# A change to a kernel

A Trainium2 kernel in raw Bass. Each change is traced through the code before it is run; then its result is given, and at the end why.

## The inputs

From the reference program:

~~~python
kernel_name = 'mk_adj_preln_d1_adj_r2_0ad647'
_drawn_inputs = setup_inputs
def setup_inputs(seed: int=0):
    np.random.seed(seed)
    _w = jnp.asarray
    def _rec_inputs():
        import jax
        import jax.numpy as jnp
        _gk = jax.random.key(seed)
        x = 7.22e-05 + 1 * jax.random.normal(jax.random.fold_in(_gk, 1), (64, 128, 1024), jnp.float32)
        _a = jax.random.bernoulli(jax.random.fold_in(_gk, 2), 0.0625, (128, 128))
        _a = jnp.logical_or(_a, jnp.swapaxes(_a, -1, -2))
        _a = jnp.logical_or(_a, jnp.eye(128, dtype=bool))
        _af = _a.astype(jnp.float32)
        _af = _af * jax.random.uniform(jax.random.fold_in(_gk, 3), (128, 128), jnp.float32, 0.05, 0.27663)
        adj = _af
        return (x, adj)
    x, adj = _rec_inputs()
    def _L0_gnn_setup():
        import jax, jax.numpy as jnp
        import numpy as np
        N, B, T = (1024, 16, 128)
        key = jax.random.key(seed)
        k1, k2, k3, k4 = jax.random.split(key, 4)
        x = jax.random.normal(k1, (B, T, N), dtype=jnp.float32)
        weight = jax.random.normal(k2, (T, T), dtype=jnp.float32) * (1.0 / np.sqrt(T))
        bias = jax.random.normal(k3, (T,), dtype=jnp.float32) * 0.01
        u = jax.random.uniform(k4, (N * N, 2), dtype=jnp.float32, minval=1e-06, maxval=1.0 - 1e-06)
        gumbel = -jnp.log(-jnp.log(u))
        return {'x': x, 'weight': weight, 'bias': bias, 'gumbel': gumbel}
    _L0_gnn_all = _L0_gnn_setup()
    _L0_gnn_in = {k: v for k, v in _L0_gnn_all.items() if k in ('bias', 'gumbel')}
    del _L0_gnn_all
    return {'x': x, 'adj': adj, 'L0_gnn_bias': _L0_gnn_in['bias'], 'L0_gnn_gumbel': _L0_gnn_in['gumbel']}
def setup_inputs(seed=0):
    import zlib
    import numpy as np
    out = dict(_drawn_inputs(seed))
    spreads = {}
    factors = {'L0_gnn_bias': 8.0, 'L0_gnn_gumbel': 12.466}
    for name, (base, spread) in spreads.items():
        noise = np.random.default_rng([zlib.crc32(name.encode()), seed]).standard_normal(out[name].shape)
        drawn = base * np.exp(spread * noise) if base else spread * noise
        out[name] = jnp.asarray(drawn.astype(out[name].dtype))
    for name, factor in factors.items():
        out[name] = (out[name] * factor).astype(out[name].dtype)
    return out
~~~

## The kernel

This version passes the check below. Parts that the changes do not touch are left out, as marked.

~~~python
from contextlib import ExitStack
import concourse.bass as bass
from concourse import mybir
FP32 = mybir.dt.float32
BF16 = mybir.dt.bfloat16
FP16 = mybir.dt.float16
ALU = mybir.AluOpType
ACT = mybir.ActivationFunctionType
AX_X = mybir.AxisListType.X
def gnn_kernel(nc, x, weight, bias, gumbel, out):
    B, T, N = x.shape
    C = N // 128
    HALF = 512
    QUARTER = 256
    PAIRS = B // 2
    EPS = 1e-5
    GROUP = 4
    ROUNDS = PAIRS // GROUP
    KEPT = 2 * ROUNDS
    XPAIRS = 8
    FOURS = XPAIRS // 2
    HPAIRS = 4
    LATE = 2
    QUADS = PAIRS // 2
    SPILLED = [0, 2] + list(range(GROUP, PAIRS - GROUP, GROUP))
    AHEAD = [1, 3]
    LATE_PAIRS = [PAIRS - 2, PAIRS - 1]
    ORDER = (LATE_PAIRS + AHEAD + SPILLED
# ... lines 29 to 39 stand in the diff
    gum = gumbel.rearrange("(c p d) k -> c p (d k)", c=C, p=128)
    bias_col = bias.rearrange("(p a) -> p a", a=1)
    ctx = ExitStack()
    with ctx:
        def sb(name, shape, dt=FP32):
            return ctx.enter_context(nc.sbuf_tensor(name, shape, dt))
        def sem(name):
            return ctx.enter_context(nc.semaphore(name))
        ident = sb("ident", [128, 128])
        identb = sb("identb", [128, 128], BF16)
        identh = sb("identh", [128, 128], FP16)
        ones = sb("ones", [128, 128])
        w_sb = sb("w_sb", [128, T])
# ... lines 53 to 59 left out
        node = sb("node", [128, 10, C])
# ... lines 61 to 65 left out
        xin = view(main, 0, XPAIRS * 2 * N).rearrange("p (s b n) -> p s b n", s=XPAIRS, b=2)
        h1 = view(main, 16 * N, HPAIRS * 2 * N).rearrange("p (s b n) -> p s b n", s=HPAIRS, b=2)
        dmax_diag = view(main, 26 * N + QUARTER, 128)
        early = view(main, 12 * N, 2 * N).rearrange("p (s k n) -> p s k n", s=2, k=4)
        hsum = view(main, 24 * N, N)
        wide = view(main, 25 * N, N)
        columns = hsum
        kept = view(bmem, 0, KEPT * N).rearrange("p (k n) -> p k n", k=KEPT)
        above = view(bmem, 0, C * N).rearrange("p (c n) -> p c n", c=C)
        graph = above
        adj = view(main, 4 * N, 4 * N).bitcast(BF16).rearrange("p (c n) -> p c n", c=C)
        nmask = view(main, 8 * N, 4 * N).bitcast(BF16).rearrange("p (c n) -> p c n", c=C)
        GSLOTS = 4
        gin = view(bmem, 16 * N + HALF, GSLOTS * 2 * N).rearrange("p (s n k) -> p s n k", s=GSLOTS, k=2)
        right = view(main, 12 * N, 2 * N).bitcast(FP16)
        KC = C // 2
        FROM = [max(i + 1, KC) for i in range(C)]
        RIGHT = [128 * sum(C - FROM[j] for j in range(i)) for i in range(C)]
        factor = view(main, 0, 8 * N).rearrange("p (s b n) -> p s b n", s=2, b=4)
        xres = view(main, 8 * N, XSLOTS * 2 * N).rearrange("p (s b n) -> p s b n", s=XSLOTS, b=2)
        hbuf = view(main, 14 * N, HSLOTS * N).rearrange("p (s n) -> p s n", s=HSLOTS)
        sum1 = view(main, 17 * N, N).rearrange("p (b n) -> p b n", b=2)
        sum2 = view(main, 18 * N, N).rearrange("p (b n) -> p b n", b=2)
        ring = view(main, 19 * N, RING * N).rearrange("p (s k n) -> p s k n", s=RING, k=4)
        u_keep = view(main, 22 * N, 7 * QUARTER)
# ... lines 91 to 97 stand in the diff
        def rows_cols(tile, i, j):
            return tile[:, 2 * i:2 * i + 2, QUARTER * j:QUARTER * (j + 1)]
        def blocks(tile):
            return {(i, j): rows_cols(tile, i, j) for i in range(2) for j in range(2)}
        def extra(k, n):
            return view(bmem, 8 * N + k * HALF, n * HALF)
        def four_rows(k):
            return extra(k, 4).rearrange("p (c n) -> p c n", c=KC)
        B11, B21 = blocks(graph[:, 0:KC, 0:HALF]), blocks(graph[:, KC:C, 0:HALF])
        B12, B22 = blocks(graph[:, 0:KC, HALF:N]), blocks(graph[:, KC:C, HALF:N])
        T1, T2, T4 = blocks(four_rows(0)), blocks(four_rows(4)), blocks(four_rows(8))
        T3 = B12
# ... lines 110 to 117 left out
        def a_block(quad, i, j):
            return factor[:, quad % 2, 2 * i:2 * i + 2, HALF * j:HALF * (j + 1)]
# ... lines 120 to 123 left out
        def sums_of(quad, slot):
            n = 7 * quad + slot
            home = early[:, EARLY.index(n)] if n in EARLY else ring[:, n % RING]
            return tuple(home[:, k, :] for k in range(4))
        XBANK, YBANK, ZBANK, WBANK = 0, 3, 6, 7
        ON_Y = (False, False, True, True, False, True, False)
        FRESH = (0, 4)
        def piece(slot, b):
            if b == 3:
                return ps[:, ZBANK, QUARTER * ON_Y[slot]:QUARTER * ON_Y[slot] + QUARTER]
            return ps[:, (YBANK if ON_Y[slot] else XBANK) + b, :]
# ... lines 135 to 176 left out
        s_adj = sem("s_adj")
        s_tr = sem("s_tr")
        s_sym = sem("s_sym")
        s_nm = sem("s_nm")
        s_cnt = sem("s_cnt")
        s_pmax = sem("s_pmax")
        s_gmax = sem("s_gmax")
        s_every = sem("s_every")
        s_maxed = sem("s_maxed")
        s_com = sem("s_com")
        s_right = sem("s_right")
# ... lines 188 to 202 stand in the diff
        s_relu = sem("s_relu")
        s_chunk = sem("s_chunk")
        s_weighed = sem("s_weighed")
        s_outer = sem("s_outer")
        s_comb = sem("s_comb")
        s_prod = sem("s_prod")
        s_zero = sem("s_zero")
        s_ycopy = sem("s_ycopy")
        s_ukeep = sem("s_ukeep")
        s_vkeep = sem("s_vkeep")
        s_first2 = sem("s_first2")
# ... lines 214 to 221 left out
        def wait(eng, s, value):
            if not isinstance(value, int) or value > 0:
                eng.wait_ge(s, value)
# ... lines 225 to 230 left out
            body(0)
            with eng.Fori(1, count) as r:
                body(r)
        def blk(j):
            return slice(128 * j, 128 * j + 128)
        def half(j):
            return slice(HALF * j, HALF * j + HALF)
        def squares(i, c0, c1):
            return bank((0, 2, 6, 4, 0, 2, 4, 0)[i], 2)[:, c0:c1]
        def first_col(i):
            return 0 if i < KC else 128 * i
# ... lines 242 to 251 stand in the diff
                sp.wait_ge(s_kept, 2 * g + 2)
                sp.dma_start(spill[g, :, :], kept[:, 2 * g:2 * g + 2, :].rearrange("p k n -> p (k n)")
                             ).then_inc(s_spill[g], 16)
            for p in range(PAIRS):
                if p >= XPAIRS:
                    sp.wait_ge(s_h, 2 * (p - XPAIRS) + 2)
                if p < SINGLE:
                    sp.dma_start(xin[:, p, 0, :], x[2 * p, :, :]).then_inc(s_x_first[p], 16)
                    sp.dma_start(xin[:, p, 1, :], x[2 * p + 1, :, :]).then_inc(s_x[p], 16)
                    if p == SINGLE - 1:
                        sp.dma_start(w_sb[:, :], weight).then_inc(s_in, 16)
                        sp.dma_start(bias_sb[:, :], bias_col).then_inc(s_in, 16)
                else:
                    sp.dma_start(xin[:, p % XPAIRS, :, :], x[2 * p:2 * p + 2, :, :].rearrange("b t n -> t b n")
                                 ).then_inc(s_x[p % XPAIRS], 16)
            def load_gumbel(i):
                sp.dma_start(gin[:, i % GSLOTS, :, :].rearrange("p n k -> p (n k)"), gum[i, :, :]
                             ).then_inc(s_g[i % GSLOTS], 16)
            for i in range(0, GSLOTS, 2):
                load_gumbel(i)
                load_gumbel(i + 1)
                spill_group(i)
                spill_group(i + 1)
            for i in range(GSLOTS, C):
                sp.wait_ge(s_above, i - GSLOTS + 1)
                load_gumbel(i)
            for g in range(GSLOTS, KEPT // 2):
                spill_group(g)
# ... lines 280 to 285 stand in the diff
                    sp.wait_ge(s_st[i % XSLOTS], 16 * (i // XSLOTS))
                sp.dma_start(xres[:, i % XSLOTS, :, :],
                             x[2 * ORDER[i]:2 * ORDER[i] + 2, :, :].rearrange("b t n -> t b n")
                             ).then_inc(s_res[i % XSLOTS], 16)
            def columns_of(tile, b0, b1, j):
                return tile[b0:b1, :, half(j)].rearrange("b t n -> t b n")
            def store_last():
                i, quad = PAIRS - 1, QUADS - 1
                to = out[2 * ORDER[i]:2 * ORDER[i] + 2, :, :]
                sp.wait_ge(s_low, 16 * quad + 16)
                sp.dma_start(columns_of(to, 0, 2, 1), result(quad, 1, 1)).then_inc(s_st[i % XSLOTS], 16)
                sp.wait_ge(s_end, 6)
                sp.dma_start(columns_of(to, 0, 1, 0), result(quad, 1, 0)[:, 0:1, :]).then_inc(s_st[i % XSLOTS], 16)
                sp.wait_ge(s_end, 8)
                sp.dma_start(columns_of(to, 1, 2, 0), result(quad, 1, 0)[:, 1:2, :]).then_inc(s_st[i % XSLOTS], 16)
            def store(i):
                quad = i // 2
                if i % 2:
                    sp.wait_ge(s_low, 16 * quad + 16)
                else:
                    sp.wait_ge(s_pool, 8 * quad + 8)
                sp.dma_start(out[2 * ORDER[i]:2 * ORDER[i] + 2, :, :].rearrange("b t n -> t b n"),
                             xres[:, i % XSLOTS, :, :]).then_inc(s_st[i % XSLOTS], 16)
            sp.wait_ge(s_sum, 2)
            for j in range(HSLOTS):
                load_h(j)
            sp.wait_ge(s_bits, 1)
            load_res(0)
# ... lines 314 to 339 stand in the diff
            store(PAIRS - 2)
            store_last()
            for k in range(XSLOTS):
                sp.wait_ge(s_st[k], 16 * (len(range(k, PAIRS, XSLOTS)) + (2 if k == (PAIRS - 1) % XSLOTS else 0)))
        @block.gpsimd
        def _(pool):
            pool.memset(ones[:, :], 1.0).then_inc(s_const, 1)
            pool.memset(eps_sb[:, :], EPS / 4).then_inc(s_const, 1)
            pool.memset(hsum[:, :], 0.0).then_inc(s_const, 1)
            pool.wait_ge(s_const, 3)
            pool.affine_select(out=ident[:, :], in_=ones[:, :], compare_op=ALU.is_equal, fill=0.0, base=0,
                               pattern=[[-1, 128]], channel_multiplier=1).then_inc(s_const, 1)
            pool.wait_ge(s_const, 4)
            pool.tensor_copy(identb[:, :], ident[:, :]).then_inc(s_const, 1)
            pool.tensor_copy(identh[:, :], ident[:, :]).then_inc(s_const, 1)
            def add_even(r):
                for k in range(XPAIRS):
                    pair = r * XPAIRS + k
                    pool.wait_ge(s_h, pair * 2 + 1)
                    wait(pool, s_even, pair)
                    pool.tensor_tensor(hsum[:, :], hsum[:, :], h1[:, k % HPAIRS, 0, :], ALU.add).then_inc(s_even, 1)
            rounds(pool, PAIRS // XPAIRS, add_even)
            pool.wait_ge(s_unit, 2)
            for i in range(GSLOTS, C):
                pool.wait_ge(s_spill[i // 2], 16)
# ... lines 365 to 371 stand in the diff
                pool.tensor_tensor(wide[:, :], graph[:, 0, :] if i == 1 else wide[:, :], graph[:, i, :], ALU.add
                                   ).then_inc(s_colsum, 1)
            def add(out_, in_, count):
                pool.tensor_tensor(out_, out_, in_, ALU.add).then_inc(s_pool, 1)
                return count + 1
            def finish_here(quad, j):
                y = result(quad, 0, j)
                n = 8 * quad + 4 * j
                if n:
                    pool.wait_ge(s_pool, n)
                pool.wait_ge(s_first2, 4 * quad + 2 * j + 2)
# ... lines 383 to 390 left out
            for quad in range(QUADS):
# ... lines 392 to 394 left out
        def _(act):
            act.wait_ge(s_const, 2)
            act.activation(dmax[:, 3:4], eps_sb[:, :], ACT.Sqrt)
            def std(g, turn, b0=0, b1=4):
                act.wait_ge(s_mv, turn + 1)
                act.activation(half_std[:, g % 2, b0:b1], mv[:, g % 2, b0:b1, 1], ACT.Sqrt, bias=eps_sb[:, :],
                               scale=0.25).then_inc(s_std, 1)
            def relu(k, pair, four, both_of=(0, 1)):
                act.wait_ge(s_row, four + 1)
                wait(act, s_even, pair - HPAIRS + 1)
                wait(act, s_odd, pair - HPAIRS + 1)
# ... lines 406 to 409 left out
            def first(r):
                start = isinstance(r, int) and r == 0
                end = isinstance(r, int) and r > 0
                for g in range(FOURS):
# ... lines 414 to 425 left out
                    elif not start and g % 2 == 0:
                        keep(r * 2 + g // 2, 0)
                        keep(r * 2 + g // 2, 1)
            def keep(g, b):
                n = g * 2 + b
                act.wait_ge(s_hw, n + 1)
                act.activation(kept[:, bass.ds(n, 1), :], bank(2 + 2 * b, 2).rearrange("p (a n) -> p a n", a=1),
                               ACT.Copy).then_inc(s_kept, 1)
# ... lines 434 to 438 left out
            for f in range(2):
                act.wait_ge(s_sum, f + 1)
                act.activation(wide[:, half(f)], hsum[:, half(f)], ACT.Square, scale=1.0 / B).then_inc(s_sq, 1)
            def keep_late(n, first_bank):
                act.wait_ge(s_late_hw, n + 1)
                act.activation(factor[:, 0, n, :], bank(first_bank, 2), ACT.Copy).then_inc(s_late, 1)
            keep_late(0, 2)
            act.wait_ge(s_guard, 1)
            act.activation(node[:, 1, :], node[:, 0, :], ACT.Sqrt).then_inc(s_root, 1)
            keep_late(1, 4)
            keep_late(2, 0)
            def relu_of(j):
                at, n = j % HSLOTS, STREAM[j]
                act.wait_ge(s_hload[at], 16 * (j // HSLOTS + 1))
                act.activation(hbuf[:, at, :], hbuf[:, at, :], ACT.Relu, bias=shift[:, n:n + 1],
                               scale=rstd[:, n:n + 1]).then_inc(s_relu, 1)
            keep_late(3, 0)
            def count(i):
# ... lines 457 to 459 left out
                act.activation(hsum[:, :], nmask[:, i, :], ACT.Copy, accum_out=node[:, 6, i:i + 1]
# ... lines 461 to 463 left out
            def square_right(i):
                if i < C - 1:
                    act.wait_ge(s_right, i + 1)
                act.activation(squares(i, first_col(i), N), squares(i, first_col(i), N), ACT.Square).then_inc(s_csq, 1)
            def square_left(i, j0, j1):
                act.wait_ge(s_left, i - KC + 1)
                act.activation(squares(i, 128 * j0, 128 * j1), turned(i)[:, 128 * j0:128 * j1], ACT.Square
                               ).then_inc(s_lsq, 1)
            for i in range(C):
                act.wait_ge(s_com, i + 1)
                if i < C - 1:
                    act.activation(right[:, RIGHT[i]:RIGHT[i + 1]], squares(i, 128 * FROM[i], N), ACT.Copy
                                   ).then_inc(s_right, 1)
                if i == C - 1:
                    square_left(i, 0, KC)
                    square_left(i, KC, i)
                elif i >= KC:
                    square_left(i, 0, i)
                square_right(i)
            relu_of(0)
            relu_of(1)
            act.wait_ge(s_guard, 2)
            act.activation(node[:, 1, :], node[:, 0, :], ACT.Sqrt).then_inc(s_root, 1)
            def move(to, from_, bias, s):
                if bias:
                    act.activation(to[:, 0:QUARTER], from_[:, 0:QUARTER], ACT.Identity, bias=bias_sb[:, :])
                    act.activation(to[:, QUARTER:HALF], from_[:, QUARTER:HALF], ACT.Copy).then_inc(s, 1)
# ... lines 491 to 504 stand in the diff
                act.wait_ge(s_rep, 3 + f)
                act.activation(columns[:, half(f)], ps[:, 1 + f, :], ACT.Copy).then_inc(s_repc, 1)
            weigh(0, AFTER)
            def copy_y(quad, b):
                act.wait_ge(s_prod, done(quad, 0, b))
                if quad == 0:
                    act.wait_ge(s_bits, 1)
                elif b:
                    act.wait_ge(s_fin, 8 * quad - 8 + (8, 6, 5)[b - 1])
                else:
                    act.wait_ge(s_first2, 4 * quad)
                move(piece(2, b), piece(0, b), False, s_ycopy)
            def keep_first_two(quad, slot, before):
                act.wait_ge(s_prod, done(quad, slot, 0))
                if before > 0:
                    act.wait_ge(s_pool, before)
                source = piece(slot, 0)
                act.activation(first_two[:, 0:QUARTER], source[:, 0:QUARTER], ACT.Identity, bias=bias_sb[:, :]
                               ).then_inc(s_first2, 1)
                act.activation(first_two[:, QUARTER:HALF], source[:, QUARTER:HALF], ACT.Copy).then_inc(s_first2, 1)
            def keep_bank(quad, slot, b, to, before, s):
                act.wait_ge(s_prod, done(quad, slot, b))
                if b == 0 and before > 0:
                    act.wait_ge(s_low, before)
# ... lines 529 to 534 stand in the diff
                weigh(quad, (1, 1))
                keep_first_two(quad, 1, 8 * quad)
                weigh(quad, (1, 3))
                for b in range(4):
                    keep_bank(quad, 2, b, u_keep, 16 * quad, s_ukeep)
                    weigh(quad, (2, b))
                for b in range(4):
                    keep_bank(quad, 3, b, v_keep, 16 * quad - 8, s_vkeep)
                    weigh(quad, (3, b))
                weigh(quad, (4, 1))
                weigh(quad, (5, 1))
                keep_first_two(quad, 5, 8 * quad + 4)
                weigh(quad, (6, 1))
        @block.vector
        def _(dve):
# ... lines 550 to 553 left out
            def aggregate(g, b0=0, b1=4):
                for b in range(b0, b1):
                    last = dve.bn_aggr(mv[:, g % 2, b, :], stats[:, g % 2, b, :])
                last.then_inc(s_mv, 1)
            def invert(g, turn, b0=0, b1=4):
                half, _, _, inv, *_ = rows(g, b0, b1)
                dve.wait_ge(s_std, turn + 1)
                dve.reciprocal(inv, half).then_inc(s_inv, 1)
            def quotient(g, turn, b0=0, b1=4):
                _, quot, _, inv, _, var = rows(g, b0, b1)
                dve.wait_ge(s_inv, turn + 1)
                dve.scalar_tensor_tensor(out=quot, in0=var, scalar=EPS, in1=inv, op0=ALU.add, op1=ALU.mult
                                         ).then_inc(s_quot, 1)
            def newton(g, turn, b0=0, b1=4):
                half, quot, std_, *_ = rows(g, b0, b1)
                dve.wait_ge(s_quot, turn + 1)
                dve.scalar_tensor_tensor(out=std_, in0=quot, scalar=0.25, in1=half, op0=ALU.mult, op1=ALU.add
                                         ).then_inc(s_newton, 1)
            def batches(turn, b0, b1):
                if b0:
                    return slice(B - 4 + b0, B - 4 + b1)
                return slice(turn * 4, turn * 4 + b1) if isinstance(turn, int) else bass.ds(turn * 4, 4)
            def set_rstd(g, turn, b0=0, b1=4):
                dve.wait_ge(s_newton, turn + 1)
                _, _, std_, again, *_ = rows(g, b0, b1)
                dve.reciprocal(rstd[:, batches(turn, b0, b1)], std_).then_inc(s_rstd, 1)
                dve.reciprocal(again, std_).then_inc(s_rstd, 1)
            def set_shift(g, turn, b0=0, b1=4):
                _, _, _, again, mean, _ = rows(g, b0, b1)
                dve.wait_ge(s_rstd, turn * 2 + 2)
                dve.scalar_tensor_tensor(out=shift[:, batches(turn, b0, b1)], in0=mean, scalar=-1.0, in1=again,
                                         op0=ALU.mult, op1=ALU.mult).then_inc(s_row, 1)
            def whole_chain(g, turn, b0=0, b1=4):
                invert(g, turn, b0, b1)
                quotient(g, turn, b0, b1)
                newton(g, turn, b0, b1)
                set_rstd(g, turn, b0, b1)
                set_shift(g, turn, b0, b1)
            def first(r):
                start = isinstance(r, int) and r == 0
                end = isinstance(r, int) and r > 0
                for g in range(FOURS):
# ... lines 596 to 598 left out
                    def long_step(c):
# ... lines 600 to 602 left out
                        elif f == b == 0:
                            dve.wait_ge(s_x[k], (r + 1) * 16)
                        return dve.bn_stats(stats[:, g % 2, c // 2, 6 * f:6 * f + 6], xin[:, k, b, half(f)])
                    if at_once:
# ... lines 607 to 610 left out
                        for c in range(1, 7):
# ... lines 612 to 616 left out
                            elif end and g == FOURS - 1 and c == 3:
# ... lines 618 to 649 left out
            def step(ins):
                chain[0] += 1
                ins.then_inc(s_dve, 1)
                dve.wait_ge(s_dve, chain[0])
            def inverse_root(n, scale):
                dve.wait_ge(s_root, n)
                step(dve.reciprocal(node[:, 2, :], node[:, 1, :]))
                step(dve.tensor_tensor(node[:, 3, :], node[:, 2, :], node[:, 2, :], ALU.mult))
                step(dve.tensor_tensor(node[:, 4, :], node[:, 3, :], node[:, 0, :], ALU.mult))
                step(dve.tensor_scalar(node[:, 3, :], node[:, 4, :], -0.5, 1.5, ALU.mult, ALU.add))
                step(dve.scalar_tensor_tensor(out=node[:, 5, :], in0=node[:, 3, :], scalar=scale, in1=node[:, 2, :],
                                              op0=ALU.mult, op1=ALU.mult))
            def diagonal():
                for j in range(C):
                    dve.tensor_scalar(wide[:, blk(j)], ident[:, :], node[:, 5, j:j + 1], None, ALU.mult
                                      ).then_inc(s_diag, 1)
            def threshold(i):
                dve.wait_ge(s_spill[i // 2], 16)
# ... lines 668 to 672 left out
            for f in range(2):
                dve.wait_ge(s_last_half if f == 0 else s_odd, PAIRS if f else 1)
                dve.tensor_tensor(hsum[:, half(f)], ps[:, f, :], hsum[:, half(f)], ALU.add).then_inc(s_sum, 1)
            threshold(1)
            threshold(2)
            dve.wait_ge(s_col, 1)
            dve.tensor_scalar(node[:, 0, :], ps[:, 6, 0:C], 1e-24, None, ALU.max).then_inc(s_guard, 1)
            inverse_root(1, 1.0 / B)
            diagonal()
            for f in range(2):
                dve.wait_ge(s_rep, f + 1)
                dve.tensor_tensor(hsum[:, half(f)], ps[:, 6 + f, :], hsum[:, half(f)], ALU.mult).then_inc(s_unit, 1)
            threshold(3)
            def ready(quad, whole, j):
                if quad == 0:
# ... lines 688 to 695 stand in the diff
                dve.tensor_tensor(sum1, a21, a22, ALU.add).then_inc(s_outer, 1)
                dve.tensor_tensor(a21, a11, a21, ALU.subtract).then_inc(s_outer, 1)
                dve.wait_ge(s_outer, 4 * quad + 1)
                dve.tensor_tensor(sum2, sum1, a11, ALU.subtract).then_inc(s_outer, 1)
            def outer_last(quad):
                dve.wait_ge(s_prod, done(quad, 2, 3))
                dve.tensor_tensor(sum2, a_block(quad, 0, 1), sum2, ALU.subtract).then_inc(s_outer, 1)
            def inner_sum(quad, slot, k):
                n = 7 * quad + slot
                q = stationary(quad, slot)
                s1, s2, s3, s4 = sums_of(quad, slot)
                if k == 0:
# ... lines 708 to 711 left out
                    elif slot in (2, 4):
                        dve.wait_ge(s_outer, 4 * quad + 3)
                    elif slot == 5:
                        dve.wait_ge(s_outer, 4 * quad + 4)
                    dve.tensor_tensor(s1, q[1, 0], q[1, 1], ALU.add).then_inc(s_comb, 1)
                elif k == 1:
                    dve.tensor_tensor(s3, q[0, 0], q[1, 0], ALU.subtract).then_inc(s_comb, 1)
                elif k == 2:
# ... lines 720 to 724 left out
            def inner_sums(quad, slot):
                for k in range(4):
                    inner_sum(quad, slot, k)
            for i in range(C):
# ... lines 729 to 733 left out
                dve.tensor_tensor(adj[:, i, :], bank(PSUM3[i % 3], 2), above[:, i, :], ALU.is_gt).then_inc(s_adj, 1)
            dve.wait_ge(s_late_hw, 2 * LATE)
            for i in range(C):
                dve.wait_ge(s_tr, i + 1)
                dve.tensor_tensor(nmask[:, i, :], ps[:, 4 + i % 2, :].bitcast(BF16), adj[:, i, :], ALU.max
                                  ).then_inc(s_sym, 1)
                dve.wait_ge(s_sym, i + 1)
                dve.tensor_tensor(nmask[:, i, blk(i)], nmask[:, i, blk(i)], identb[:, :], ALU.max).then_inc(s_nm, 1)
                inner_sum(0, i // 4, i % 4)
            outer_sums(0)
            dve.wait_ge(s_cnt, C)
            dve.reduce_max(dmax[:, 0:1], node[:, 6, :], AX_X).then_inc(s_pmax, 1)
            dve.wait_ge(s_pmax, 1)
            dve.tensor_scalar(dmax_diag[:, :], ident[:, :], dmax[:, 0:1], None, ALU.mult).then_inc(s_gmax, 1)
            for i in range(C):
                for f in range(1 if i < C - 1 else 2):
                    cols = slice(0, N) if i < C - 1 else half(f)
                    if i >= KC:
# ... lines 752 to 769 stand in the diff
            dve.wait_ge(s_col, 2)
# ... lines 771 to 777 stand in the diff
            diagonal()
            dve.wait_ge(s_bits, 1)
            dve.memset(piece(0, 3), 0.0).then_inc(s_zero, 1)
            dve.wait_ge(s_rows, 1)
            made = [0]
            def scaled(i, f):
                dve.scalar_tensor_tensor(out=graph[:, i, half(f)], in0=graph[:, i, half(f)],
                                         scalar=node[:, 9, i:i + 1], in1=columns[:, half(f)],
                                         op0=ALU.mult, op1=ALU.mult).then_inc(s_scaled, 1)
                made[0] += 1
            def minus(to, a, b, after):
# ... lines 789 to 801 left out
            for i in range(KC):
                scaled(i, 0)
            for g in range(GSLOTS, KEPT // 2):
                dve.wait_ge(s_spill[g], 16)
            inner_of(0)
            for i in range(KC, C):
# ... lines 808 to 820 left out
            def prepare(slot):
                if slot == 3:
                    inner_of(3)
                elif slot == 4:
# ... lines 825 to 828 left out
                elif slot == 5:
                    inner_of(5)
                elif slot == 6:
# ... lines 832 to 879 left out
            def finish_last():
                quad = QUADS - 1
# ... lines 882 to 904 left out
            for quad in range(QUADS):
                if quad:
                    outer_sums(quad)
                    inner_sums(quad, 2)
# ... lines 909 to 911 left out
                if quad:
                    inner_sums(quad, 3)
# ... lines 914 to 916 left out
                if quad:
                    inner_sums(quad, 4)
# ... lines 919 to 921 left out
                inner_sums(quad, 5)
                if quad == 0:
                    prepare(6)
                inner_sums(quad, 6)
                if quad == QUADS - 1:
                    finish_kept(quad, 0, u_keep, s_ukeep, 16 * quad)
                add_kept(quad, 4, v_keep, s_vkeep, s_g22)
                if quad + 1 < QUADS:
                    inner_sums(quad + 1, 0)
                finish_kept(quad, 1, v_keep, s_g22, 16 * quad + (0 if quad + 1 < QUADS else 8))
                finish(quad, 1)
                if quad + 1 < QUADS:
# ... lines 934 to 936 left out
                    inner_sums(quad + 1, 1)
            finish_last()
        @block.tensor
        def _(pe):
            pe.wait_ge(s_const, 6)
            pe.wait_ge(s_in, 32)
            def times_weight(h, first_bank):
                for c in range(C):
                    last = pe.matmul(ps[:, first_bank + c // 4, blk(c % 4)], h[:, blk(c)], w_sb[:, :],
                                     start=True, stop=True)
                return last
# ... lines 948 to 950 left out
            def first(r):
                start = isinstance(r, int) and r == 0
                end = isinstance(r, int) and r > 0
                def keep_product(k, b, n):
                    n = n if start else r * 4 + 2 + n
                    wait(pe, s_kept, n - 1)
                    times_weight(h1[:, k % HPAIRS, b, :], 2 + 2 * b).then_inc(s_hw, 1)
                for k in range(XPAIRS):
                    pair = r * XPAIRS + k
                    pe.wait_ge(s_h, pair * 2 + 2)
                    for f in range(2):
                        last = pe.matmul(ps[:, f, :], ident[:, :], h1[:, k % HPAIRS, 1, half(f)],
                                         start=start and k == 0, stop=True, skip_group_check=True)
                        if end and k == XPAIRS - 1 and f == 0:
                            last.then_inc(s_last_half, 1)
                    last.then_inc(s_odd, 1)
# ... lines 967 to 969 left out
                    elif start and k in (3, 5):
                        keep_product(k - 1, 0, k - 1)
                        keep_product(k - 1, 1, k)
                    elif not start and k < 2:
                        keep_product(0, k, k)
                    elif not start and not end and k in (4, 5):
                        keep_product(4, k - 4, k - 2)
                    elif end and k == XPAIRS - 2:
                        pe.wait_ge(s_kept, KEPT)
                        late_times_weight(0, 2)
            rounds_to_last(pe, PAIRS // XPAIRS, first)
            def column_sums(b):
                for j in range(C):
                    if j % KC == 0:
                        pe.wait_ge(s_sq, j // KC + 1)
                    last = pe.matmul(ps[:, b, j:j + 1], wide[:, blk(j)], ones[:, 0:1], start=True, stop=True)
                last.then_inc(s_col, 1)
            def replicate(first_bank, before):
                for j in range(C):
                    pe.wait_ge(s_diag, before + j + 1)
                    last = pe.matmul(ps[:, first_bank + j // 4, blk(j % 4)], ones[:, :], wide[:, blk(j)],
                                     start=True, stop=True)
                    if j % 4 == 3:
                        last.then_inc(s_rep, 1)
# ... lines 994 to 997 left out
            for i in range(C):
# ... lines 999 to 1002 left out
                for f in range(2):
                    if i == 0:
                        pe.wait_ge(s_unit, f + 1)
                    last = pe.matmul(ps[:, PSUM3[i % 3] + f, :], hsum[:, blk(i)], hsum[:, half(f)],
                                     start=True, stop=True)
                last.then_inc(s_dot, 1)
# ... lines 1009 to 1011 left out
            def transposes(i):
                if i >= 2:
                    pe.wait_ge(s_sym, i - 1)
                for j in range(C):
                    last = pe.transpose(ps[:, 4 + i % 2, :].bitcast(BF16)[:, blk(j)], adj[:, j, blk(i)], identb[:, :])
                last.then_inc(s_tr, 1)
            def common(i, k):
                for f in range(2):
                    cols = slice(max(first_col(i), HALF * f), HALF * (f + 1))
                    if cols.start < cols.stop:
                        last = pe.matmul(squares(i, cols.start, cols.stop), nmask[:, k, blk(i)], nmask[:, k, cols],
                                         start=k == 0, stop=k == C - 1)
                if k == C - 1:
                    last.then_inc(s_com, 1)
            def left(i):
                if i >= KC + 2:
                    pe.wait_ge(s_lsq, i - KC - 1)
                else:
                    pe.wait_ge(s_edge, 3)
                pe.wait_ge(s_right, i)
                for j in range(i):
                    at = RIGHT[j] + 128 * (i - FROM[j])
                    last = pe.transpose(turned(i)[:, blk(j)], right[:, at:at + 128], identh[:, :])
                last.then_inc(s_left, 1)
# ... lines 1036 to 1048 left out
            full(2)
            pe.wait_ge(s_sym, C)
            full(3)
            pe.wait_ge(s_edge, 1)
            full(4)
            pe.wait_ge(s_edge, 2)
            full(5)
            left(4)
            left(5)
            pe.wait_ge(s_edge, 4)
            full(6)
            left(6)
# ... lines 1061 to 1077 stand in the diff
            pe.wait_ge(s_maxed, 1)
            for b in range(YBANK + 1, WBANK):
# ... lines 1080 to 1095 stand in the diff
            weigh(0, AFTER)
            pe.wait_ge(s_repc, 2)
            def free(quad, slot, b):
                if b == 3:
                    if slot == 0:
                        pe.wait_ge(s_zero, 2 * quad + 1)
                    elif slot == 1:
                        pe.wait_ge(s_ycopy, 4 * quad + 4)
                    elif slot == 2:
                        pe.wait_ge(s_zero, 2 * quad + 2)
                    elif slot == 3:
                        pe.wait_ge(s_ukeep, 4 * quad + 4)
                    elif slot == 4:
                        pe.wait_ge(s_vkeep, 4 * quad + 4)
                    elif slot == 5:
                        pe.wait_ge(s_g22, 4 * quad + 4)
                    elif slot == 6:
                        pe.wait_ge(s_fin, 8 * quad + 5)
# ... lines 1114 to 1119 stand in the diff
                    pe.wait_ge(s_ukeep, 4 * quad + b + 1)
# ... lines 1121 to 1126 stand in the diff
                    pe.wait_ge(s_vkeep, 4 * quad + b + 1)
                elif slot == 6:
                    pe.wait_ge(s_g22, 4 * quad + b + 1)
            for quad in range(QUADS):
                for slot in range(7):
                    n = 7 * quad + slot
                    q = stationary(quad, slot)
                    s1, s2, s3, s4 = sums_of(quad, slot)
                    moving = MOVING[slot]
                    t1, t2, t3, t4 = inner[slot]
                    pe.wait_ge(s_comb, 4 * n + 4)
                    if quad == 0:
                        pe.wait_ge(s_inner, slot + 1)
                    for b, parts in enumerate((((q[0, 0], moving[0, 0]), (s2, t2)),
# ... lines 1141 to 1144 left out
                        for e, (left_, right_) in enumerate(parts):
                            for c in range(2):
                                last = pe.matmul(piece(slot, b)[:, QUARTER * e:QUARTER * (e + 1)], left_[:, blk(c)],
                                                 right_[:, c, :], start=slot in FRESH and b < 3 and e == c == 0,
                                                 stop=c == 1, skip_group_check=True)
                        last.then_inc(s_prod, 1)
                        weigh(quad, (slot, b))
_INS = ["x", "adj", "L0_gnn_bias", "L0_gnn_gumbel"]
def kernel(**inputs):
# ... lines 1154 to 1159 left out
    for name in _INS:
        a = _np.ascontiguousarray(inputs[name])
        arrays[f"in_{name}"] = a
        args.append(nc.dram_tensor(f"in_{name}", a.shape, _mybir.dt.from_np(a.dtype), kind="ExternalInput").ap())
    shape = arrays["in_x"].shape
    args.append(nc.dram_tensor("out_0", shape, FP32, kind="ExternalOutput").ap())
# ... lines 1166 to 1168 left out
~~~

## The check

Each version is built for the chip and then run in the instruction-level simulator with its race detector on. The run must end, and the outputs must be finite and agree with the reference within bounds. A version can fail by a data race, a semaphore race, a deadlock, NaN or inf, wrong values, a read of memory that it has not written, or a refusal by the build. The simulator fills memory that was never written with NaN and refuses most reads of bytes that still belong to an earlier tile. The race detector takes semaphore waits and drains, with what follows from them, as order. Queue order serves between TensorE's matmuls and transposes, except in the row-tile case below; on another engine it does not order a compute instruction's write after an earlier compute instruction's read, whatever the distance. It also counts as data races, when nothing orders them, two engines on one PSUM bank and 32-partition quadrant, reads included; two matmuls from different row tiles of one tiling mode into one bank and quadrant; and two Pool instructions in which different Q7 cores both read or both write the same 16 partitions, the cores being counted from each operand's start partition. A wait on an engine's compute instruction covers its earlier compute instructions. Most reads of SBUF or PSUM bytes last written under another tensor's name are refused, padding included.

## Change 1, to the kernel above

~~~diff
--- before.py
+++ after.py
@@ -29,11 +29,14 @@
              + [p for p in range(PAIRS) if p not in LATE_PAIRS + AHEAD + SPILLED])
     LOADED = range(2, 2 + len(SPILLED) // 2)
     WEIGHED = [1, *range(2 + len(SPILLED) // 2, QUADS)]
-    TURN = {quad: turn for turn, quad in enumerate(WEIGHED)}
+    EXTRA = WEIGHED[1]
     STREAM = [2 * p + b for quad in WEIGHED for p in ORDER[2 * quad:2 * quad + 2] for b in range(2)]
     BEFORE, AFTER = (-1, 0), (-1, 1)
-    FIRST_CHUNKS = (BEFORE, AFTER, AFTER, AFTER, (1, 3), (1, 3), (1, 3), (1, 3))
+    FIRST_CHUNKS = (BEFORE,) * 2 + (AFTER,) * 4 + ((1, 3),) * 6
     CHUNKS = ((0, 1), (1, 1), (2, 1), (3, 1), (3, 3), (4, 1), (5, 1), (6, 1))
+    PLACES = {quad: FIRST_CHUNKS if quad == 0 else CHUNKS[::2] if quad + 1 == EXTRA else CHUNKS
+              for quad in range(QUADS - 1) if quad + 1 in WEIGHED}
+    FIRST_OF = {quad: sum(len(PLACES[q]) for q in PLACES if q < quad) for quad in PLACES}
     HSLOTS = 3
     XSLOTS = 3
     RING = 3
@@ -91,7 +94,7 @@
         v_keep = view(main, 22 * N + 7 * QUARTER, 7 * QUARTER)
         first_two = view(main, 22 * N + 14 * QUARTER, HALF)
         both = view(main, 22 * N + 16 * QUARTER, QUARTER)
-        spill = nc.dram_tensor("spill", [KEPT // 2, 128, 2 * N], FP32)
+        spill = nc.dram_tensor("spill", [KEPT // 2 + 1, 128, 2 * N], FP32)
         ps = ctx.enter_context(nc.psum_tensor("ps", [128, 8, HALF], FP32))
         def bank(k, n=1):
             return ps[:, k:k + n, :].rearrange("p k n -> p (k n)")
@@ -188,15 +191,15 @@
         s_left = sem("s_left")
         s_csq = sem("s_csq")
         s_lsq = sem("s_lsq")
-        s_mask = sem("s_mask")
         s_edge = sem("s_edge")
+        s_some = sem("s_some")
         s_colsum = sem("s_colsum")
         s_rows = sem("s_rows")
         s_repc = sem("s_repc")
         s_bits = sem("s_bits")
         s_scaled = sem("s_scaled")
         s_inner = sem("s_inner")
-        s_spill = [sem(f"s_spill{k}") for k in range(KEPT // 2)]
+        s_spill = [sem(f"s_spill{k}") for k in range(KEPT // 2 + 1)]
         s_back = sem("s_back")
         s_res = [sem(f"s_res{k}") for k in range(XSLOTS)]
         s_hload = [sem(f"s_hload{k}") for k in range(HSLOTS)]
@@ -242,10 +245,13 @@
         def turned(i):
             return ps[:, 6 + i % 2, :].bitcast(FP16)
         PSUM3 = (6, 2, 4)
-        def chunks(quad):
-            if quad + 1 not in WEIGHED:
-                return ()
-            return CHUNKS if quad else FIRST_CHUNKS
+        def chunk_home(quad, k):
+            nth, h = k // 2, half(k % 2)
+            if quad == 0 and k >= 8:
+                return hbuf[:, nth % HSLOTS, h]
+            return factor[:, (quad + 1) % 2, nth + (2 if quad + 1 == EXTRA else 0), h]
+        def chunk_bank(quad, k):
+            return XBANK if quad == 0 and k % 2 else WBANK
         @block.sync
         def _(sp):
             def spill_group(g):
@@ -280,6 +286,8 @@
             def load_h(j):
                 if j >= HSLOTS:
                     sp.wait_ge(s_chunk, 2 * (j - HSLOTS) + 2)
+                if j == 7:
+                    sp.wait_ge(s_spill[KEPT // 2], 32)
                 sp.dma_start(hbuf[:, j % HSLOTS, :], x[STREAM[j], :, :]).then_inc(s_hload[j % HSLOTS], 16)
             def load_res(i):
                 if i >= XSLOTS:
@@ -314,26 +322,30 @@
             load_res(1)
             for quad in range(QUADS):
                 if quad == 1:
+                    for b in range(2):
+                        sp.wait_ge(s_weighed, 10 + 2 * b)
+                        sp.dma_start(spill[KEPT // 2, :, N * b:N * b + N], hbuf[:, (4 + b) % HSLOTS, :]
+                                     ).then_inc(s_spill[KEPT // 2], 16)
                     sp.wait_ge(s_prod, done(0, 4, 3))
                     load_res(2)
-                if quad + 1 in LOADED:
+                if quad + 1 in LOADED or quad + 1 == EXTRA:
                     sp.wait_ge(s_prod, 28 * quad)
-                    for k in range(2):
+                    for k in range(2 if quad + 1 in LOADED else 1):
                         g = 2 * (quad + 1 - LOADED[0]) + k
-                        sp.wait_ge(s_spill[g], 16)
+                        sp.wait_ge(s_spill[g], 16 if quad + 1 in LOADED else 32)
                         sp.dma_start(factor[:, (quad + 1) % 2, 2 * k:2 * k + 2, :].rearrange("p b n -> p (b n)"),
                                      spill[g, :, :]).then_inc(s_back, 16)
                 if quad:
                     store(2 * quad - 2)
-                turn = TURN.get(quad + 1, 0)
-                if turn:
-                    load_h(4 * turn + 2)
+                now = FIRST_OF[quad] // 2 if quad in PLACES else 0
+                if now:
+                    load_h(now + 2)
                 if quad:
                     store(2 * quad - 1)
                     load_res(2 * quad + 1)
-                for m in range(3):
-                    j = 4 * turn + 3 + m
-                    if quad + 1 in WEIGHED and j < len(STREAM):
+                for m in range(len(PLACES[quad]) // 2 if quad in PLACES else 1):
+                    j = now + 3 + m
+                    if quad in PLACES and j < len(STREAM) and not (m == len(PLACES[quad]) // 2 - 1):
                         load_h(j)
                     if m == 0 and quad and quad + 1 < QUADS:
                         load_res(2 * quad + 2)
@@ -365,7 +377,7 @@
                 pool.wait_ge(s_g[i % GSLOTS], 32)
                 pool.tensor_tensor(above[:, i, :], gin[:, i % GSLOTS, :, 1], gin[:, i % GSLOTS, :, 0], ALU.subtract
                                    ).then_inc(s_above2, 1)
-            for i in range(1, C - 3):
+            for i in range(1, C - 2):
                 pool.wait_ge(s_edge, i + 1)
                 if i > 1:
                     pool.wait_ge(s_colsum, i - 1)
@@ -491,14 +503,13 @@
                 else:
                     act.activation(to, from_, ACT.Copy).then_inc(s, 1)
             def weigh(quad, at):
-                for k, place in enumerate(chunks(quad)):
+                for k, place in enumerate(PLACES.get(quad, ())):
                     if place == at:
-                        n = 8 * TURN[quad + 1] + k
+                        n = FIRST_OF[quad] + k
                         act.wait_ge(s_chunk, n + 1)
-                        act.activation(factor[:, (quad + 1) % 2, k // 2, half(k % 2)], ps[:, WBANK, :], ACT.Copy
-                                       ).then_inc(s_weighed, 1)
+                        act.activation(chunk_home(quad, k), ps[:, chunk_bank(quad, k), :], ACT.Copy).then_inc(s_weighed, 1)
                         j = n // 2 + 2
-                        if k % 2 and j < len(STREAM):
+                        if k % 2 and j < len(STREAM) and not (quad == 0 and k > 8):
                             relu_of(j)
             weigh(0, BEFORE)
             for f in range(2):
@@ -529,6 +540,9 @@
                 width = QUARTER if b == 3 else HALF
                 move(to[:, HALF * b:HALF * b + width], piece(slot, b), b == 0, s)
             for quad in range(QUADS):
+                if quad == 1:
+                    relu_of(len(PLACES[0]) // 2)
+                    relu_of(len(PLACES[0]) // 2 + 1)
                 for b in range(4):
                     copy_y(quad, b)
                     weigh(quad, (0, b))
@@ -688,8 +702,12 @@
                     dve.wait_ge(s_late, 2 * LATE if whole else LATE)
                 elif quad in LOADED:
                     dve.wait_ge(s_back, 32 * (quad + 1 - LOADED[0]))
+                elif quad == EXTRA:
+                    dve.wait_ge(s_back, 32 * len(LOADED) + 16)
+                    if whole:
+                        dve.wait_ge(s_weighed, FIRST_OF[quad - 1] + 4)
                 else:
-                    dve.wait_ge(s_weighed, 8 * TURN[quad] + (8 if whole else 3 + j))
+                    dve.wait_ge(s_weighed, FIRST_OF[quad - 1] + (8 if whole else 3 + j))
             def outer_sums(quad):
                 a11, a21, a22 = (a_block(quad, i, j) for i, j in ((0, 0), (1, 0), (1, 1)))
                 ready(quad, True, 0)
@@ -752,18 +770,14 @@
                         dve.wait_ge(s_lsq, i - KC + 1 + f)
                     if i < C - 1 or f:
                         dve.wait_ge(s_csq, i + 1)
-                        diag = squares(i, 128 * i, 128 * i + 128)
-                        own = adj[:, i, blk(i)]
-                        dve.scalar_tensor_tensor(out=own, in0=diag, scalar=1.0, in1=own, op0=ALU.is_gt,
-                                                 op1=ALU.mult).then_inc(s_mask, 1)
-                        dve.wait_ge(s_mask, i + 1)
                     dve.tensor_tensor(graph[:, i, cols], squares(i, cols.start, cols.stop), adj[:, i, cols], ALU.mult
                                       ).then_inc(s_edge, 1)
+            dve.tensor_scalar(node[:, 8, :], node[:, 6, :], 1.0, None, ALU.is_gt).then_inc(s_some, 1)
+            inner_sums(0, 2)
             dve.wait_ge(s_every, 1)
             dve.reduce_max(dmax[:, 1:2], ps[:, ZBANK, 0:128], AX_X).then_inc(s_maxed, 1)
             dve.wait_ge(s_maxed, 1)
             step(dve.reciprocal(dmax[:, 2:3], dmax[:, 1:2]))
-            inner_sums(0, 2)
             dve.wait_ge(s_left, KC)
             inner_sums(0, 3)
             inner_sums(0, 4)
@@ -771,7 +785,9 @@
             degrees = bank(2, 2).rearrange("p (c n) -> p c n", c=C)
             step(dve.tensor_scalar(node[:, 7, :], degrees[:, :, 0], dmax[:, 2:3], None, ALU.mult))
             dve.tensor_scalar(node[:, 0, :], node[:, 7, :], 1e-6, None, ALU.max).then_inc(s_guard, 1)
-            step(dve.tensor_scalar(node[:, 8, :], node[:, 7, :], 0.0, None, ALU.is_gt))
+            dve.wait_ge(s_some, 1)
+            step(dve.scalar_tensor_tensor(out=node[:, 8, :], in0=node[:, 7, :], scalar=0.0, in1=node[:, 8, :],
+                                          op0=ALU.is_gt, op1=ALU.mult))
             inverse_root(2, 1.0)
             step(dve.tensor_tensor(node[:, 5, :], node[:, 5, :], node[:, 8, :], ALU.mult))
             dve.tensor_scalar(node[:, 9, :], node[:, 5, :], dmax[:, 2:3], None, ALU.mult).then_inc(s_rows, 1)
@@ -1061,17 +1077,17 @@
             pe.wait_ge(s_edge, 5)
             full(7)
             left(7)
-            for part, source in enumerate((graph[:, C - 3, :], graph[:, C - 2, :], wide[:, :], graph[:, C - 1, :])):
-                if part < 2:
-                    pe.wait_ge(s_edge, C - 2 + part)
+            for part, source in enumerate((graph[:, C - 2, :], graph[:, C - 1, :], wide[:, :])):
+                if part == 0:
+                    pe.wait_ge(s_edge, C - 1)
                 elif part == 2:
-                    pe.wait_ge(s_colsum, C - 4)
+                    pe.wait_ge(s_colsum, C - 3)
                 for j in range(C):
-                    if part == 3:
+                    if part == 1:
                         pe.wait_ge(s_edge, C + j // KC)
                     last = pe.matmul(ps[:, 2 + j // KC, blk(j % KC)], source[:, blk(j)], ones[:, :],
                                      start=part == j % KC == 0, stop=True, skip_group_check=True)
-                if part == 1:
+                if part == 0:
                     pe.wait_ge(s_gmax, 1)
                     pe.matmul(ps[:, ZBANK, 0:128], ones[:, :], dmax_diag[:, :], start=True, stop=True).then_inc(s_every, 1)
             last.then_inc(s_col, 1)
@@ -1080,16 +1096,18 @@
                 last = pe.matmul(ps[:, b, :], identb[:, :], nmask[:, 0, half(0)], start=True, stop=True)
             last.then_inc(s_bits, 1)
             def weigh(quad, at):
-                for k, place in enumerate(chunks(quad)):
+                for k, place in enumerate(PLACES.get(quad, ())):
                     if place == at:
-                        n = 8 * TURN[quad + 1] + k
+                        n = FIRST_OF[quad] + k
                         j = n // 2
                         pe.wait_ge(s_relu, j + 1)
-                        if n:
-                            pe.wait_ge(s_weighed, n)
+                        wait(pe, s_weighed, n - 1 if quad == 0 else n)
+                        if place == (1, 3) and quad == 0:
+                            pe.wait_ge(s_first2, 2)
                         for c in range(KC):
-                            last = pe.matmul(ps[:, WBANK, blk(c)], hbuf[:, j % HSLOTS, blk(KC * (k % 2) + c)],
-                                             w_sb[:, :], start=True, stop=True)
+                            last = pe.matmul(ps[:, chunk_bank(quad, k), blk(c)],
+                                             hbuf[:, j % HSLOTS, blk(KC * (k % 2) + c)], w_sb[:, :],
+                                             start=True, stop=True)
                         last.then_inc(s_chunk, 1)
             weigh(0, BEFORE)
             replicate(1, C)
@@ -1114,6 +1132,8 @@
                 elif slot == 0:
                     if quad:
                         pe.wait_ge(s_g21, 4 * quad - 4 + b + 1)
+                    elif b == 0:
+                        pe.wait_ge(s_weighed, FIRST_CHUNKS.index((1, 3)))
                 elif slot in (1, 2):
                     pe.wait_ge(s_ycopy, 4 * quad + b + 1)
                 elif slot == 3:
@@ -1121,6 +1141,8 @@
                 elif slot == 4:
                     if b == 0:
                         pe.wait_ge(s_first2, 4 * quad + 2)
+                        if quad == 0:
+                            pe.wait_ge(s_weighed, len(FIRST_CHUNKS))
                     else:
                         pe.wait_ge(s_fin, 8 * quad + (4, 2)[b - 1])
                 elif slot == 5:
~~~

### Trace

1. Hunks in order.
 - Constants: TURN becomes EXTRA, PLACES and FIRST_OF, and FIRST_CHUNKS grows to 12.
 - `spill` gains one group; `s_spill` gains one entry; `s_mask` goes and `s_some` arrives.
 - `chunks` becomes `chunk_home` (hbuf or factor) and `chunk_bank` (bank 0 or 7).
 - `load_h` gains a wait on `s_spill[KEPT // 2]` at j == 7.
 - SP quad loop: two new spill DMAs at quad 1, a reload for EXTRA, new load_h indices.
 - Pool: column sums run to C - 3.
 - ScalarE: new weigh targets, some relus skipped, two relus added at quad 1.
 - VectorE: new `ready` branch, mask removed, node[:, 8] computed in two parts, inner_sums(0, 2) moved.
 - TensorE: degree sum in three parts, weigh banks and waits, two new waits in `free`.

2. Constants. B=64, so PAIRS=32, QUADS=16, ROUNDS=8, KEPT=16, C=8. SPILLED has 2 + 6 = 8 entries, so LOADED = 2..5, WEIGHED = [1, 6..15], EXTRA = 6. PLACES has quad 0 (12 chunks), quad 5 (4 chunks, `CHUNKS[::2]`) and quads 6..14 (8 each). FIRST_OF is 0, 12, 16, 24, and so on. STREAM has 44 rows: rows 0..3 serve quad 1 and rows 4..7 serve quad 6. Chunks 8..11 therefore finish rows 4 and 5 early, and quad 5 finishes rows 6 and 7 in factor slots 2 and 3. The indices agree.

3. Spill and semaphores: is `s_spill[8]` in range? KEPT//2 + 1 = 9 entries, in DRAM and in semaphores, so yes. `spill_group` runs for g = 0..7, so index 8 is raised only in the `quad == 1` block, by two DMAs of 16 each. The reload for EXTRA has g = 2*(6-2) = 8 and waits for 32, which matches.

4. chunk_home in hbuf: does ScalarE overwrite rows that TensorE still needs? Chunks 8 and 9 use row 4, slot 4 % 3 = 1; chunks 10 and 11 use row 5, slot 2. Chunk k reads only half k%2 of its row, and the copy into that half follows `act.wait_ge(s_chunk, n + 1)`. The in-place copy closes.

5. Reuse of those hbuf slots: row 7 goes to slot 1 (7 % 3), which holds the result of row 4. `if j == 7: sp.wait_ge(s_spill[KEPT // 2], 32)` protects it, and row 8 in slot 2 is loaded later on the same queue. The data side is safe. The question left is when SP reaches load_h(7) relative to the DMAs that satisfy it.

6. SP by hand. Before the loop, load_h(0), (1), (2) are issued.
 - Quad 0: the `quad == 1` block is skipped; quad+1 = 1 is neither in LOADED nor EXTRA; there are no stores; `now = FIRST_OF[0] // 2` = 0, so no load_h(now + 2). Then `for m in range(len(PLACES[quad]) // 2 ...)` runs m = 0..5 with j = 3 + m. The exclusion `not (m == len(PLACES[quad]) // 2 - 1)` removes only m = 5, that is j = 8.
 - m = 0 gives load_h(3), waiting s_chunk 2; m = 1 gives load_h(4), 4; m = 2 gives load_h(5), 6; m = 3 gives load_h(6), 8.
 - m = 4 gives load_h(7): s_chunk 2*(7-3)+2 = 10, then s_spill[8] >= 32.

7. Can that last wait be met? The only increments of s_spill[8] are `sp.dma_start(spill[KEPT // 2, ...)` under `if quad == 1`, on the same SP stream, one loop trip after quad 0. SP stands at the wait and does not reach the DMAs behind it. The quad loop is printed whole in the hunk, from `load_res(1)` to the final `load_res`, so no hidden line issues the spill earlier. The semaphore therefore stays at 0 and SP stops for good.

8. Does the schedule elsewhere ask for row 7 in quad 0 or later? Quad 5 has now = 12//2 = 6 and starts with load_h(8), then j = 9; quad 6 starts with load_h(10). Row 7 is thus loaded only by the m = 4 trip of quad 0. On ScalarE, quad 1 opens with relu_of(6) and relu_of(7); the second waits s_hload[1] >= 48, which needs that DMA. ScalarE stops there too, and the others follow. The stop does not depend on timing: it lies in one engine's program order.

9. Could a different failure come before it? Chunk banks: odd chunks of quad 0 write bank 0.
 - Chunk 1 at BEFORE follows the degree sums, which waited s_edge up to 9, so VectorE's reads of squares(7) in banks 0 and 1 are done.
 - Slot 0, b 0 waits s_weighed >= 6, the index of the first (1, 3), so chunks 0..5 have been copied out.
 - At (1, 3), slot 1's bank 0 result is read by keep_first_two, and TensorE waits s_first2 >= 2 first. Slot 4, b 0 waits s_weighed >= 12.
 - `wait(pe, s_weighed, n - 1)` allows two chunks in flight, in alternating banks 7 and 0; chunk n's bank was last used by chunk n-2, whose copy is increment n-1. This closes.

10. Relu order: k = 1, 3, 5, 7 give relus 2..5; k = 9 and 11 are skipped. Relus 0..5 all exist for chunks 0..11, so TensorE does reach s_chunk 10 and SP does reach the s_spill wait.

11. Degree path: Pool adds graph rows 0..5 with five increments of s_colsum, C - 3 = 5. TensorE adds row 6 after s_edge 7 and row 7 after 8 and 9. The counts agree. node[:, 8] is first written after s_cnt was waited for, and read after s_some. The replaced diagonal mask touches values only, and the outputs are not judged if the run does not end.

12. Weighing: the bank reuse, the hbuf copies and the counts close, but the wait in load_h(7) at quad 0 stands before its only producer on its own queue. That is certain on every schedule, ahead of any finer question about values. The forecast is a hang with SP at s_spill[8] and ScalarE at s_hload[1].

Verdict before the run: it deadlocks (chance of passing: 3 in 100).

### Result

The version deadlocked.

~~~text
DeadlockException: Deadlock detected!
simulate(): machine quiescent with 45 timeline(s) still parked — deadlock:
  core 0 I-1319: parked on SemWait { wait: SyncWait { sync_type: semaphore, id: 181, ant_name: Some("s_hload1"), wait_mode: sem_ge_imm, wait_value: Some(48), wait_reg: None }, receive_overhead_ns: 8 }
  core 0 I-158: parked on SemWait { wait: SyncWait { sync_type: semaphore, id: 175, ant_name: Some("s_spill8"), wait_mode: sem_ge_imm, wait_value: Some(32), wait_reg: None }, receive_overhead_ns: 0 }
  core 0 I-2980: parked on SemWait { wait: SyncWait { sync_type: semaphore, id: 179, ant_name: Some("s_res2"), wait_mode: sem_ge_imm, wait_value: Some(16), wait_reg: None }, receive_overhead_ns: 11 }
  core 0 I-546: parked on SemWait { wait: SyncWait { sync_type: semaphore, id: 193, ant_name: Some("s_first2"), wait_mode: sem_ge_imm, wait_value: Some(6), wait_reg: None }, receive_overhead_ns: 35 }
  core 0 I-5749: parked on SemWait { wait: SyncWait { sync_type: semaphore, id: 190, ant_name: Some("s_ycopy"), wait_mode: sem_ge_imm, wait_value: Some(5), wait_reg: None }, receive_overhead_ns: 29 }
[cut]
~~~

## Trying a fix

Step 7 found it. The parked I-158 is SP's `s_spill8` wait for 32 in `load_h(7)` at quad 0, ahead of its producers; I-1319 is step 8's `relu_of(7)` at `s_hload1` 48. The repair must issue row 7 after both spill DMAs and before anything needs it.

~~~diff
--- before.py
+++ after.py
@@ -327,4 +327,5 @@
                         sp.dma_start(spill[KEPT // 2, :, N * b:N * b + N], hbuf[:, (4 + b) % HSLOTS, :]
                                      ).then_inc(s_spill[KEPT // 2], 16)
+                    load_h(7)
                     sp.wait_ge(s_prod, done(0, 4, 3))
                     load_res(2)
@@ -346,5 +347,5 @@
                 for m in range(len(PLACES[quad]) // 2 if quad in PLACES else 1):
                     j = now + 3 + m
-                    if quad in PLACES and j < len(STREAM) and not (m == len(PLACES[quad]) // 2 - 1):
+                    if quad in PLACES and j < len(STREAM) and m < len(PLACES[quad]) // 2 - (1 if quad else 2):
                         load_h(j)
                     if m == 0 and quad and quad + 1 < QUADS:
~~~

Quad 0 now loads rows 3 to 6; row 7 follows both spill DMAs, whose waits for `s_weighed` 10 and 12 need only chunks of quad 0. Rows 8 and 9 still load in quad 5, so every row loads once and `s_hload1` reaches 48. No cycle appears. The remaining risk is a fault that the hang hid, in the new bank-0 chunks, the degree sums or left-out lines. Chance of passing: 82 in 100.

The patched version passed the check.

The pass confirms that the run ends with right values once row 7 is requested behind both spill DMAs; no chip ran the patched version. It cures the fault: the wait on `s_spill[KEPT // 2]` stays, and its producers now come first. `load_res(2)` stands behind the completion of those spills. The two hunks were run only together.

## Why change 1 failed

The deciding rule follows from the code: one engine's stream cannot pass a wait to reach its own producer. A chip would hang as well; the Trainium skill's page on debugging hangs names unsatisfiable semaphore waits as a cause. Before the change, `load_h` had no wait on `s_spill`, and quad 0 asked only for rows 3 to 5.

The trace in hindsight. The forecast was right. Step 7 decided it, and steps 6 and 8 supply the numbers. The pass of the patched version bears out steps 9 to 11 in the simulator only: the bank 0 and 7 sharing, the relu order and the degree counts, whose lines the repair leaves alone. The trace named no second fault, and the run showed none.

To carry over. When a change adds a wait to a helper that one queue calls in a loop, find the helper's earliest call that takes that wait and check that every increment it needs can come while the queue stands there. A producer on the same queue must be issued before the wait, which is easily missed when it stands under a later trip's condition; a producer on another queue must not itself depend on anything behind the wait.
